# A change to a kernel

A Trainium2 kernel in raw Bass. Each change is traced through the code before it is run; then its result is given, and at the end why.

## The inputs

The reference program's inputs, by name, type and shape:

~~~text
x: float32 [2, 1024, 256]
ctx_1024: float32 [2, 77, 256]
fside_1x16xSxS2_0: float32 [1, 16, 1024, 77]
mask_Bx1x1xS2_ff0: float32 [2, 1, 1, 77]
L0_attn_Wq: float32 [256, 256]
L0_attn_Wk: float32 [256, 256]
L0_attn_Wv: float32 [256, 256]
L0_attn_Wff: float32 [256, 256]
L0_attn_bff: float32 [256]
L0_xattn_Wq: float32 [256, 1024]
L0_xattn_Wk: float32 [256, 1024]
L0_xattn_Wv: float32 [256, 1024]
L0_xattn_Wo: float32 [1024, 256]
L0_xattn_bo: float32 [256]
L0_ffn_ln_g: float32 [256]
L0_ffn_ln_b: float32 [256]
L0_ffn_attn_w: float32 [256, 256]
L0_ffn_attn_b: float32 [256]
L0_ffn_gate_w: float32 [256, 8]
L0_ffn_w1: float32 [8, 256, 1024]
L0_ffn_b1: float32 [8, 1024]
L0_ffn_w2: float32 [8, 1024, 256]
L0_ffn_b2: float32 [8, 256]
L0_ffn_next_w: float32 [256, 256]
L0_ffn_next_b: float32 [256]
L1_attn_adj_rows: int32 [32768]
L1_attn_adj_cols: int32 [32768]
L1_attn_adj_vals: float32 [32768]
L1_attn_wq: float32 [256, 64]
L1_attn_wk: float32 [256, 64]
L1_attn_wv_w: float32 [256, 256]
L1_attn_wv_b: float32 [256]
L1_attn_qkv_w: float32 [256, 1536]
L1_attn_out_w: float32 [512, 256]
L1_attn_out_b: float32 [256]
L1_attn_conv_w: float32 [8, 1, 33, 1]
L1_xattn_Wq: float32 [256, 1024]
L1_xattn_Wk: float32 [256, 1024]
L1_xattn_Wv: float32 [256, 1024]
L1_xattn_Wo: float32 [1024, 256]
L1_ffn_Wg: float32 [8, 256, 256]
L1_ffn_Wu: float32 [8, 256, 256]
L1_ffn_Wd: float32 [8, 256, 256]
L1_ffn_Wr: float32 [256, 8]
L1_ffn_temperature: float32 [1]
~~~

## The kernel

This version passes the check below. Parts that the changes do not touch are left out, as marked.

~~~python
from contextlib import ExitStack
import numpy as np
import concourse.bass as bass
from concourse import mybir
F32 = mybir.dt.float32
F32R = mybir.dt.float32r
BF16 = mybir.dt.bfloat16
I32 = mybir.dt.int32
ALU = mybir.AluOpType
ACT = mybir.ActivationFunctionType
AX = mybir.AxisListType.X
class Signal:
# ... lines 13 to 26 left out
    def wait_ge(self, signal, n):
        self.wait_value(signal, signal.base + n * signal.step)
# ... lines 29 to 76 left out
    def over(self, name, first, skip, shape, dt=F32R):
        return self.nc.alloc_sbuf_tensor_at(name, shape, dt, offset=self.places[first] + skip)
def mm(pe, o, l, r, first=True, last=True):
# ... lines 80 to 99 left out
class Edges:
# ... lines 101 to 114 left out
        self.PL = sb(c, "e_PL", [128, 4])
# ... lines 116 to 192 left out
    def edges_sp(self, sp):
        A = self.K.A
# ... lines 195 to 234 left out
    def lot_dve(self, v, i):
        lot = slice(64 * i, 64 * i + 64)
# ... lines 237 to 278 left out
def stats_dve(K, v, var_dve, sd_act, before):
    SA = K.SA
# ... lines 281 to 294 left out
def stage_a(K, block):
# ... lines 296 to 334 left out
    ou_act, sel_pe, rb_dve, rq_dve, out_pe, out_dve, var_dve, sd_act, norm_done, xn_pe, xn_act = K.signals(11)
    E = K.edges
    ROOTS = (slice(0, 8), slice(8, 12), slice(12, 16))
    U = [(b, g4, qh) for b in range(2) for g4 in range(4) for qh in range(2)]
    def schedule():
# ... lines 340 to 374 left out
        for i in range(8):
            at(8, (9 + 2 * i if i < 4 else 9 + 3 * i), "out", 0, i)
            at(10, 2 * i + 2, "norm", i)
            at(10, 2 * i + 4, "turn", i)
        at(10, 0, "root", 0)
# ... lines 380 to 388 left out
        for u in range(16):
            for n in range(16):
# ... lines 391 to 406 left out
                if u:
                    if n == 3:
                        yield "spread", u - 1
                    if n == 7:
                        yield "recip", u - 1
                    if n == 11:
                        yield "scale", u - 1
# ... lines 414 to 425 left out
        yield "scale", 15
        for i in range(4):
            yield "out", 1, i
        yield "root", 1
        for i in range(4, 8):
            yield "out", 1, i
            yield "norm", 4 + i
            yield "turn", 4 + i
        yield "root", 2
        for i in range(12, 16):
            yield "norm", i
            yield "turn", i
# ... lines 438 to 440 left out
    for job in jobs:
        if job[0] in ("s", "out") or job[:3] == ("prep", 0, 0) or job == ("scale", 15):
            place[job] = 2 * (couples % 2)
            couples += 1
        elif job[0] in ("st", "xt", "prep", "prep_v", "turn", "ctx", "m") or job[0] == "sums":
# ... lines 446 to 456 left out
    def tensor(_):
        free = {}
# ... lines 459 to 461 left out
        for job in jobs:
# ... lines 463 to 471 left out
            elif kind == "prep":
                b, gi, half, which = a
                W = WP[which]
                src = slice(b * 1024 + half * 512, b * 1024 + half * 512 + 512)
# ... lines 476 to 481 left out
            elif kind == "prep_v":
                b, kt = a
                src = slice(b * 1024 + kt * 128, b * 1024 + kt * 128 + 128)
# ... lines 485 to 506 left out
            elif kind == "s":
# ... lines 508 to 514 left out
                for e in range(2):
                    rows = slice(64 * e, 64 * e + 48)
# ... lines 517 to 526 left out
            elif kind == "st":
# ... lines 528 to 533 left out
                rows = slice(64 * e, 64 * e + 64)
# ... lines 535 to 550 left out
            elif job == ("scale", 15):
# ... lines 552 to 555 left out
                free[bk] = (rb_dve, 2)
# ... lines 557 to 569 left out
            elif kind == "turn":
# ... lines 571 to 575 left out
    def vector(_):
# ... lines 577 to 586 left out
        for job in jobs:
            kind, *a = job
            bk = place.get(job)
            if kind == "prep":
                b, gi, half, which = a
                H, L = HL[2 * which], HL[2 * which + 1]
                cols = slice(half * 512, half * 512 + 512)
# ... lines 594 to 617 left out
            elif kind == "recip":
# ... lines 619 to 623 left out
            elif kind == "scale" and a[0] == 15:
# ... lines 625 to 627 left out
                for h in range(2):
                    cols = slice(256 * h, 256 * h + 256)
                    ins = v.e.reciprocal(RB[1][:, cols], bank(bk)[:, cols])
                    v.step(ins, rb_dve)
# ... lines 632 to 644 left out
            elif kind == "root":
                r, = a
                v.wait_ge(sd_act, r + 1)
                v.step(v.e.reciprocal(K.SA[:, ROOTS[r], 8], K.SA[:, ROOTS[r], 9]))
            elif kind == "norm":
                t, = a
                standard(K, v, t, X[:, t, :]).then_inc(*norm_done.up())
    def stack(q, k, part):
# ... lines 653 to 657 left out
        S, parts = ((QS, (0, 1, 0)), (KS, (2, 2, 3)))[part % 2]
        e, r = divmod(part // 2, 3)
        rows = slice(64 * (k % 2) + 32 * e, 64 * (k % 2) + 32 * e + 32)
        dma(q, S[i][64 * e + 16 * r:64 * e + 16 * r + 16, :, :], HL[parts[r]][rows, :]).then_inc(*stack_in[i].up())
    def scalar(_):
        s.wait_ge(eps_pool, 1)
        for job in jobs:
            kind, *a = job
            bk = place.get(job)
            if kind in ("xt", "turn"):
                i, = a
                s.wait_ge(xt_pe if kind == "xt" else xn_pe, i + 1)
                if kind == "turn":
# ... lines 671 to 674 left out
            elif kind == "prep":
                b, gi, half, which = a
                cols = slice(half * 512, half * 512 + 512)
# ... lines 678 to 703 left out
            elif kind == "st":
# ... lines 705 to 711 left out
                s.e.activation(PB[t % NP][:, e, :], bank(bk), ACT.Exp, scale=1.0 / 16).then_inc(*st_act.up())
# ... lines 713 to 725 left out
            elif kind == "root":
                r, = a
                s.wait_ge(var_dve, r + 1)
                s.e.activation(K.SA[:, ROOTS[r], 9], K.SA[:, ROOTS[r], 7], ACT.Sqrt,
                               bias=K.epsc[:, 0:1]).then_inc(*sd_act.up())
    def gpsimd(_):
# ... lines 732 to 745 left out
        for job in jobs:
# ... lines 747 to 761 left out
            elif kind == "scale" and a[0] < 15:
# ... lines 763 to 769 left out
    def sync(_):
# ... lines 771 to 773 left out
        def load(n, W, landed):
            dma(sp, W, A[n].rearrange("(c p) n -> p c n", p=128)).then_inc(*landed.up())
        load_x(0)
        load_x(1)
        load("L0_attn_WqT", WL[0], wq_in)
        load("L0_attn_WkT", WL[1], wk_in)
        load("L0_attn_WvT", WV[:, :, :], wv_in)
# ... lines 781 to 784 left out
        for job in jobs:
# ... lines 786 to 791 left out
            elif kind == "weights":
                for k in (6, 7):
                    sp.wait_ge(stack_in[k % 3], 12 * (k // 3 + 1))
                K.W0.load(sp, A, "k", "L0_xattn_Wk")
                K.W0.load(sp, A, "q", "L0_xattn_Wq")
# ... lines 797 to 828 left out
            elif kind == "recip":
# ... lines 830 to 841 left out
class Weights:
# ... lines 843 to 845 left out
    def load(self, sp, A, which, name):
        if which in "qk":
            W, landed = (self.WQ, self.wq_in) if which == "q" else (self.WK, self.wk_in)
            for k in range(2):
                dma(sp, W[k], A[name][128 * k:128 * k + 128, :]).then_inc(*landed.up())
        else:
            W, landed = (self.WV, self.wv_in) if which == "v" else (self.WO, self.wo_in)
            dma(sp, W, A[name].rearrange("(c p) n -> p c n", p=128)).then_inc(*landed.up())
def stage_ctx(K, block, pre, scale, W, first):
# ... lines 855 to 888 left out
    groups = [slice(0, 6), slice(6, 12), slice(12, 16)]
# ... lines 890 to 892 left out
    def schedule():
# ... lines 894 to 905 left out
        for i in range(16 + lag):
# ... lines 907 to 915 left out
            if first:
                if 6 <= i < 9:
                    yield "xt", 2 * i - 12
                if 1 <= i < 17:
                    yield "turn", i - 1
# ... lines 921 to 925 left out
            else:
# ... lines 927 to 932 left out
                if 1 <= i < 17:
                    yield "turn", i - 1
                if 4 < i < 20 and i % 4 == 1:
                    yield "root", (i - 5) // 4
                if 5 < i < 20 and i % 4 == 2:
                    yield "norm", (i - 6) // 4
# ... lines 939 to 955 left out
    def tensor(_):
        K.behind(pe)
        free = {}
# ... lines 959 to 961 left out
        for job in jobs:
# ... lines 963 to 1026 left out
            elif kind == "turn":
# ... lines 1028 to 1069 left out
    def vector(_):
        K.behind(v)
        for job in jobs:
# ... lines 1073 to 1144 left out
            elif kind == "xt" and first:
                i, = a
                cols = slice(128 * i, 128 * i + 128)
# ... lines 1148 to 1151 left out
            elif kind == "norm":
                q, = a
                four = slice(4 * (q % 2), 4 * (q % 2) + 4)
# ... lines 1155 to 1159 left out
    def scalar(_):
        K.behind(s)
        for job in jobs:
# ... lines 1163 to 1184 left out
            elif kind == "exp":
                i, = a
                ss = SS[i % 2]
                if first:
                    s.wait_ge(sub_dve, 3 * (i + 1))
                    s.e.activation(ss[:, :, :], ss[:, :, :], ACT.Exp, scale=scale).then_inc(*exp_act.up())
# ... lines 1191 to 1196 left out
            elif kind == "turn":
# ... lines 1198 to 1212 left out
            elif kind == "root":
                q, = a
                four = slice(4 * (q % 2), 4 * (q % 2) + 4)
# ... lines 1216 to 1231 left out
    def sync(_):
# ... lines 1233 to 1237 left out
        if first:
            dma(sp, K.ZB[:, :], A["L0_xattn_bo"].rearrange("(o d) -> o d", o=1).broadcast_to([128, 256])).then_inc(*bo_in.up())
            W.load(sp, A, "v", "L0_xattn_Wv")
            W.load(sp, A, "o", "L0_xattn_Wo")
# ... lines 1242 to 1263 left out
        else:
            K.experts.load_router(sp, A)
            for e in range(2):
                K.experts.load(sp, A, e)
    K.run(block, tensor, vector, scalar, gpsimd, sync)
    c.close()
def stage_c(K, block):
    A, X, XT, ident, bank = K.A, K.X, K.XT, K.ident, K.bank
    pe, v, s, g, sp = K.pe, K.dve, K.act, K.pool, K.sp
    E = K.edges
    c = ExitStack()
    sb = K.sb
    NP = 5
    QH = [sb(c, f"c_QH{i}", [128, 512], F32R) for i in range(3)]
    QL = [sb(c, f"c_QL{i}", [128, 512], F32R) for i in range(3)]
    KH = [sb(c, f"c_KH{i}", [128, 1024], F32R) for i in range(2)]
    KL = [sb(c, f"c_KL{i}", [128, 1024], F32R) for i in range(2)]
    MR = [sb(c, f"c_MR{i}", [128, 512], F32R) for i in range(3)]
    ON = sb(c, "c_ON", [128, 128], F32R)
    VV = sb(c, "c_VV", [128, 8, 1024])
    OT = K.OT
    PB = [sb(c, f"c_P{i}", [128, 2, 512]) for i in range(NP)]
    AC = [sb(c, f"c_AC{i}", [128, 2, 512]) for i in range(2)]
    SR = sb(c, "c_SR", [128, 512])
    SQ = sb(c, "c_SQ", [128, 8])
    RQ = sb(c, "c_RQ", [128, 8])
    RB = [sb(c, f"c_RB{i}", [128, 512]) for i in range(2)]
    W0 = K.W0
    MX = sb(c, "c_MX", [128, 2, 2, 4, 2])
    MM = sb(c, "c_MM", [128, 8])
    MT = sb(c, "c_MT", [8, 2, 128], F32R)
    split_w = K.over("c_WS", "LS", 0, [128, 2, 2, 2, 128])
    WS = [[split_w[:, w, part, :, :] for part in range(2)] for w in range(2)]
    XH = [K.coarse[:, k, :] for k in range(2)]
    WOF, WVF = K.fine[0][:, :, :], K.over("c_WVF", "b_WV", 0, [128, 2, 1024])[:, :, :]
    mdram = K.nc.dram_tensor("c_m", [2, 8, 128], F32R, kind="Internal").ap()
    sdram = K.nc.dram_tensor("c_s", [2, 512], F32, kind="Internal").ap()
    rdram = K.nc.dram_tensor("c_r", [128, 8], F32, kind="Internal").ap()
    m_out = [K.landing() for _ in range(2)]
    m_in = [K.landing() for _ in range(2)]
    s_out, s_in, r_out, r_in = [K.landing() for _ in range(4)]
    fill_pool, ws_act, ws_dve = K.signals(3)
    fine_in, wo_in = [K.landing() for _ in range(2)]
    k_pe, kh_act, kl_dve, q_pe, qh_act, ql_dve = K.signals(6)
    smax_pe, smax_dve, mrow_dve, mrow_pe, mt_dve = K.signals(5)
    st_pe, st_act, pv_pe, acc_dve, acc_pool, sum_pe, sr_act, rq_dve, rb_dve, ou_act, ot_pool = K.signals(11)
    xv_pe, xv_act, v_pe, v_act, v_dve = K.signals(5)
# ... lines 1311 to 1319 stand in the diff
        for w in (1, 0):
            yield "coarse", 0, w
            yield "fine", 0, w
        yield "prep_k", 0, 0
        yield "prep_q", 0
        yield "prep_k", 0, 1
        yield "prep_q", 1
        for b in range(2):
            yield "turn_x", b, 0
            for kt in range(8):
                if kt < 7:
                    yield "turn_x", b, kt + 1
                yield "prep_v", b, kt
                if kt < 6:
                    yield "send", 2
                if b == 0:
                    yield "s", 0, kt
                    if kt >= 4:
                        yield "s", 1, kt - 4
            for w in (1, 0):
                yield "coarse", 8 * b + 1, w
                yield "fine", 8 * b + 1, w
            if b:
                yield "fetch", 2
            if b == 0:
                yield "row", 0
                yield "m", 0
            else:
                for t in range(8):
                    yield "out", t
                    if t % 2:
                        yield "send", 1
                yield "root", 0
            for w in range(16 * b, 16 * b + 16):
                first = w == 16 * b
                for n in range(8):
                    yield "st", w, n
                    if n == 5 and w + 1 < W:
                        yield "m", w + 1
                    if w in (16, 17) and n in (2, 3):
                        for t in range(2):
                            yield "norm", 4 * (w - 16) + 2 * (n - 2) + t
                    if w % 2 and w % 16 != 15 and w // 2 + 2 < 16:
                        if n in (2, 3):
                            yield "coarse", w // 2 + 2, 3 - n
                        if n == 4:
                            yield "fine", w // 2 + 2, 1
                            yield "fine", w // 2 + 2, 0
                    if 3 <= n < lead(w) + 3:
                        yield "add", w, n - 3
                    if n - 1 > lead(w):
                        yield "acc", w, n - 1
                    if n == 0 and not first:
                        yield "acc", w - 1, 7
                    if w in (17, 18) and n % 2 == 0:
                        yield "turn", 4 * (w - 17) + n // 2
                    if n == 1 and not first and w - 2 >= 16 * b:
# ... lines 1377 to 1382 stand in the diff
                        continue
                    ahead = w + 1 if n < 4 else w + 2
                    if ahead < W:
                        yield "s", ahead, (n + 3) % 8
                    if n in (1, 7) and w % 2 == 0 and w + 2 < W:
                        yield "prep_k", w // 2 + 1, n // 7
                    if n == 3 - w % 2 * 2 and w + 2 < W:
                        yield "prep_q", w + 2
                    if n > 1:
                        yield "pv", w, n - 3
                    elif not first:
                        yield "pv", w - 1, 6
                        yield "turn_ou", w - 1
                    if n == 5 and not first:
                        yield "sum", w - 1
                    if ahead < W:
# ... lines 1399 to 1405 stand in the diff
            w = 16 * b + 15
            yield "add", w, 5
# ... lines 1408 to 1432 stand in the diff
    def tensor(_):
        K.behind(pe)
        free = {}
        def bank_free(bk):
            if bk in free:
                pe.wait_ge(*free[bk])
        def product(w, P, bk, src):
            b = P // 8
            pe.wait_ge(ws_dve, 2 * P + 2 - w)
            if b:
                pe.wait_ge(fine_in, 2 if P > 8 else 1)
            fine = WVF if P > 8 else WOF
            high, low = WS[w]
            parts = [(W, part, k) for k in range(2) for W, part in (
                (high, XH[k][:, src]), (low, XH[k][:, src]), (high, fine[:, k, src.start - 1024 * b:src.stop - 1024 * b]))]
            for q, (W, part, k) in enumerate(parts):
                ins = mm(pe, bank(bk), W[:, k, :], part, q == 0, q == 5)
            return ins
        for job in jobs:
            kind, *a = job
            if kind == "prep_k":
                P, half = a
                b, p = divmod(P, 8)
                bk = prep_bank(P, True)
                src = slice(b * 1024 + half * 512, b * 1024 + half * 512 + 512)
                bank_free(bk)
                product(1, P, bk, src).then_inc(*k_pe.up())
                free[bk] = (kl_dve, nth[job])
            elif kind == "prep_q":
                w, = a
                b, u = divmod(w, 16)
                p, qh = divmod(u, 2)
                bk = prep_bank(w // 2, False)
                src = slice(b * 1024 + qh * 512, b * 1024 + qh * 512 + 512)
                bank_free(bk)
                product(0, w // 2, bk, src).then_inc(*q_pe.up())
                free[bk] = (ql_dve, w + 1)
            elif kind == "s":
                w, j = a
                P = w // 2
                kh, qt = divmod(j, 4)
                pe.wait_ge(qh_act, w + 1)
                pe.wait_ge(kh_act, 2 * P + kh + 1)
                bank_free(0)
                for h in range(2):
                    rows = slice(64 * h, 64 * h + 64)
                    ins = mm(pe, bank(h), QH[w % 3][rows, qt * 128:qt * 128 + 128],
                             KH[P % 2][rows, 512 * kh:512 * kh + 512])
                ins.then_inc(*smax_pe.up())
                free[0] = (smax_dve, nth[job])
            elif kind == "m":
                w, = a
                pe.wait_ge(mrow_dve, w + 1)
                bank_free(7)
                pe.e.transpose(bank(7)[0:8, 0:128], MM[:, :], ident[:, :]).then_inc(*mrow_pe.up())
                free[7] = (mt_dve, w + 1)
            elif kind == "st":
                w, kt = a
                P, t = w // 2, 8 * w + kt
                bk = 2 + 2 * (t % 2)
                cols = slice(kt * 128, kt * 128 + 128)
                pe.wait_ge(ql_dve, w + 1)
                pe.wait_ge(kl_dve, 2 * P + kt // 4 + 1)
                bank_free(bk)
                bank_free(bk + 1)
                for i, (left, right) in enumerate(((KH[P % 2][:, cols], QH[w % 3]), (KH[P % 2][:, cols], QL[w % 3]),
                                                   (KL[P % 2][:, cols], QH[w % 3]), (ON[:, :], MR[w % 3]))):
                    if i == 3:
                        pe.wait_ge(m_in[w % 2], 2 * (w // 2 + 1))
                    for h in range(2):
                        rows = slice(64 * h, 64 * h + 64)
                        ins = mm(pe, bank(bk + h), left[rows, :], right[rows, :], i == 0, i == 3)
                ins.then_inc(*st_pe.up())
                free[bk] = free[bk + 1] = (st_act, t + 1)
            elif kind == "pv":
                w, kt = a
                b, u = divmod(w, 16)
                p, t = u // 2, 8 * w + kt
                pe.wait_ge(st_act, t + 2)
                pe.wait_ge(v_act, 8 * (b + 1))
                pe.wait_ge(v_dve, 8 * (b + 1))
                if kt == 0:
                    bank_free(6)
                for i in range(2):
                    for h in range(2):
                        ins = mm(pe, bank(6)[64 * h:64 * h + 64, :], VV[:, kt + i, 128 * p + 64 * h:128 * p + 64 * h + 64],
                                 PB[(t + i) % NP][:, h, :], kt + i == 0, kt + i == 7)
                ins.then_inc(*pv_pe.up())
                free[6] = (ou_act, w + 1)
# ... lines 1522 to 1534 stand in the diff
                bank_free(bk)
                transposed(K, pe, X, 8 * b + kt, bk, xv_pe)
                free[bk] = (xv_act, nth[job])
            elif kind == "prep_v":
                b, kt = a
                xk = halves(K.LS[:, kt % 4, :])
                pe.wait_ge(xv_act, nth[job])
                for h in range(2):
                    bk = 2 + 2 * (kt % 2) + h
                    bank_free(bk)
                    mm(pe, bank(bk), xk[:, 0, :], W0.WV[:, 0, 512 * h:512 * h + 512], True, False)
                    mm(pe, bank(bk), xk[:, 1, :], W0.WV[:, 1, 512 * h:512 * h + 512], False, True).then_inc(*v_pe.up())
                    free[bk] = (v_dve if h else v_act, nth[job])
            elif kind == "out":
                t, = a
                bk = 2 + t % 4
                pe.wait_ge(ot_pool, 16 * (t // 8) + 15 + t % 8 // 4)
                pe.wait_ge(wo_in, 1)
                bank_free(bk)
                for p in range(8):
                    ins = mm(pe, bank(bk)[:, 0:256], OT[:, p, t % 8 * 128:t % 8 * 128 + 128], W0.WO[:, p, :], p == 0, p == 7)
                ins.then_inc(*wo_pe.up())
                free[bk] = (wo_dve, t + 1)
            elif kind == "turn":
                t, = a
                bk = turn_bank(t)
                bank_free(bk)
                pe.wait_ge(norm_done, t + 1)
                transposed(K, pe, X, t, bk, xt_pe)
                free[bk] = (xt_act, t + 1)
    def prep_bank(P, key):
        return 7 if P or key else 6
    def weight(w, P, k):
        return (W0.WQ, W0.WK)[w][k][:, P % 8 * 128:P % 8 * 128 + 128]
    def vector(_):
        K.behind(v)
        for job in jobs:
            kind, *a = job
            if kind == "fine":
                P, w = a
                v.wait_ge(ws_act, 2 * P + 2 - w)
                for k in range(2):
                    ins = tt(v, WS[w][1][:, k, :], weight(w, P, k), WS[w][0][:, k, :].bitcast(F32), ALU.subtract)
                ins.then_inc(*ws_dve.up())
            elif kind == "prep_k":
                P, half = a
                cols = slice(half * 512, half * 512 + 512)
# ... lines 1582 to 1591 left out
                v.e.reduce_max(MX[:, w % 2, :, qt, kh], bank(0, 2).rearrange("p (h n) -> p h n", h=2), AX,
                               negate=True).then_inc(*smax_dve.up())
            elif kind == "add":
                w, more = a
                t = 8 * w + more
                v.wait_ge(st_act, t + 2)
                if more:
                    v.wait_ge(acc_dve, leads(w) + more)
                elif w > 1:
                    v.wait_ge(sum_pe, w - 1)
                tt(v, AC[w % 2][:, :, :], (AC[w % 2] if more else PB[t % NP])[:, :, :], PB[(t + 1) % NP][:, :, :],
                   ALU.add).then_inc(*acc_dve.up())
            elif kind == "row":
                w, = a
                v.wait_ge(smax_dve, nth["s", w, 7])
                if w:
                    v.wait_ge(mrow_pe, w)
                red(v, MM[:, :], MX[:, w % 2, :, :, :].rearrange("p h q k -> p (h q) k"), ALU.min).then_inc(*mrow_dve.up())
            elif kind == "m":
                w, = a
                v.wait_ge(mrow_pe, w + 1)
                if w > 1:
                    v.wait_ge(m_out[w % 2], w // 2)
                v.e.tensor_copy(MT[:, w % 2, :], bank(7)[0:8, 0:128]).then_inc(*mt_dve.up())
            elif kind == "sum" and direct(a[0]):
                w, = a
                v.wait_ge(sum_pe, w + 1)
                v.wait_ge(ot_pool, w - 1)
                v.e.reciprocal(RB[w % 2][:, :], bank(7)).then_inc(*rb_dve.up())
            elif kind == "recip":
                w, = a
                v.wait_ge(s_in, chained(w))
                if chained(w) > 1:
                    v.wait_ge(r_out, chained(w) - 1)
                v.e.reciprocal(RQ[:, :], SQ[:, :]).then_inc(*rq_dve.up())
            elif kind == "prep_v":
                b, kt = a
                v.wait_ge(v_pe, 2 * nth[job])
                if b:
                    v.wait_ge(pv_pe, 64)
                v.e.tensor_copy(VV[:, kt, 512:1024], bank(3 + 2 * (kt % 2))).then_inc(*v_dve.up())
            elif kind == "out":
                t, = a
                v.wait_ge(wo_pe, t + 1)
                tt(v, X[:, t, :], bank(2 + t % 4)[:, 0:256], X[:, t, :], ALU.add).then_inc(*wo_dve.up())
                v.wait_ge(wo_dve, t + 1)
# ... lines 1638 to 1644 stand in the diff
                v.wait_ge(sd_act, r + 1)
                v.step(v.e.reciprocal(K.SA[:, ROOTS[r], 8], K.SA[:, ROOTS[r], 9]))
            elif kind == "norm":
                t, = a
                standard(K, v, t, X[:, t, :]).then_inc(*norm_done.up())
                v.wait_ge(norm_done, t + 1)
                v.step(v.e.bn_stats(K.SA[:, t, 0:6], X[:, t, :]))
                v.e.bn_aggr(K.SA[:, t, 6:8], K.SA[:, t, 0:6]).then_inc(*stat_dve.up())
    def scalar(_):
        K.behind(s)
        for job in jobs:
            kind, *a = job
            if kind == "coarse":
                P, w = a
                if P and w:
                    s.wait_ge(k_pe, 2 * P)
                elif P:
                    s.wait_ge(q_pe, 2 * P)
                if P % 8 == 1:
                    s.wait_ge(v_pe, 16 * (P // 8 + 1))
                for k in range(2):
                    ins = s.e.copy(WS[w][0][:, k, :], weight(w, P, k))
                ins.then_inc(*ws_act.up())
            elif kind == "prep_k":
                P, half = a
                cols = slice(half * 512, half * 512 + 512)
                s.wait_ge(k_pe, nth[job])
                if P > 1:
                    s.wait_ge(st_pe, 16 * (P - 1))
                s.e.copy(KH[P % 2][:, cols], bank(prep_bank(P, True))).then_inc(*kh_act.up())
            elif kind == "prep_q":
                w, = a
                s.wait_ge(q_pe, w + 1)
                if w > 2:
                    s.wait_ge(st_pe, 8 * (w - 2))
                s.e.copy(QH[w % 3][:, :], bank(prep_bank(w // 2, False))).then_inc(*qh_act.up())
            elif kind == "st":
                w, kt = a
                t = 8 * w + kt
                s.wait_ge(st_pe, t + 1)
                if t >= NP:
                    s.wait_ge(pv_pe, (t - NP) // 2 + 1)
                    s.wait_ge(*added(t - NP))
                s.e.activation(PB[t % NP][:, :, :].rearrange("p h n -> p (h n)"), bank(2 + 2 * (t % 2), 2), ACT.Exp,
                               scale=0.125).then_inc(*st_act.up())
            elif kind == "turn_ou":
# ... lines 1691 to 1699 left out
            elif kind == "sum" and not direct(a[0]):
                w, = a
                s.wait_ge(sum_pe, w + 1)
                if chained(w) > 1:
                    s.wait_ge(s_out, 2 * (chained(w) - 1))
                s.e.copy(SR[:, :], bank(7)).then_inc(*sr_act.up())
            elif kind == "turn_x":
                b, kt = a
                s.wait_ge(xv_pe, nth[job])
                if kt < 4:
                    s.wait_ge(q_pe, 16 * b + 2)
                if nth[job] > 4:
                    s.wait_ge(v_pe, 2 * (nth[job] - 4))
                s.e.copy(halves(K.LS[:, kt % 4, :]), halves(bank(6 + kt % 2)[:, 0:256])).then_inc(*xv_act.up())
            elif kind == "prep_v":
                b, kt = a
                s.wait_ge(v_pe, 2 * nth[job] - 1)
                if b:
                    s.wait_ge(pv_pe, 64)
                s.e.copy(VV[:, kt, 0:512], bank(2 + 2 * (kt % 2))).then_inc(*v_act.up())
            elif kind == "root":
                r, = a
                s.wait_ge(var_dve, r + 1)
                s.e.activation(K.SA[:, ROOTS[r], 9], K.SA[:, ROOTS[r], 7], ACT.Sqrt,
                               bias=K.epsc[:, 0:1]).then_inc(*sd_act.up())
            elif kind == "turn":
                t, = a
                s.wait_ge(xt_pe, t + 1)
                s.e.copy(XT[:, :, t * 128:t * 128 + 128], halves(bank(turn_bank(t))[:, 0:256])).then_inc(*xt_act.up())
    def gpsimd(_):
        K.behind(g)
        g.step(g.e.memset(ON[:, :].bitcast(F32), 1.0))
        for i in range(3):
            g.step(g.e.memset(MR[i][:, :].bitcast(F32), 0.0), fill_pool)
        for job in jobs:
            kind, *a = job
            if kind == "send":
                E.send(g, a[0])
            elif kind == "acc":
                w, kt = a
                t = 8 * w + kt
                g.wait_ge(st_act, t + 1)
                g.wait_ge(acc_dve, leads(w + 1))
                g.step(tt(g, AC[w % 2][:, :, :], AC[w % 2][:, :, :], PB[t % NP][:, :, :], ALU.add), acc_pool)
            elif kind == "scale":
                w, = a
                b, u = divmod(w, 16)
# ... lines 1747 to 1753 stand in the diff
                g.step(tt(g, ot, ot, RB[w % 2][:, :], ALU.mult), ot_pool)
    def sync(_):
        K.behind(sp)
        for job in jobs:
            kind, *a = job
            if kind == "m":
                w, = a
                sp.wait_ge(mt_dve, w + 1)
                dma(sp, mdram[w % 2], MT[:, w % 2, :]).then_inc(*m_out[w % 2].up())
                sp.wait_ge(m_out[w % 2], w // 2 + 1)
                sp.wait_ge(fill_pool, 3)
                if w > 2:
                    sp.wait_ge(st_pe, 8 * (w - 2))
                for h in range(2):
                    dma(sp, MR[w % 3][64 * h:64 * h + 1, :],
                        mdram[w % 2][4 * h:4 * h + 4, :].rearrange("j q -> (j q)").rearrange("(o n) -> o n", o=1)).then_inc(
                        *m_in[w % 2].up())
            elif kind == "fetch":
                n, = a
                if n == 1:
                    sp.wait_ge(q_pe, 18)
                    dma(sp, W0.WO, A["L0_xattn_Wo"].rearrange("(c p) n -> p c n", p=128)).then_inc(*wo_in.up())
                else:
                    sp.wait_ge(K.fine_out, 1)
                    if n:
                        sp.wait_ge(v_pe, 32)
                    else:
                        sp.wait_ge(q_pe, 16)
                    dma(sp, WVF if n else WOF, K.fdram).then_inc(*fine_in.up())
            elif kind == "spread":
                w, = a
                sp.wait_ge(sr_act, chained(w))
                for h in range(2):
                    dma(sp, sdram[h:h + 1, :], SR[64 * h:64 * h + 1, :]).then_inc(*s_out.up())
                sp.wait_ge(s_out, 2 * chained(w))
                if chained(w) > 1:
                    sp.wait_ge(rq_dve, chained(w) - 1)
                dma(sp, SQ[:, :], sdram.rearrange("h (p k) -> (h p) k", k=8)).then_inc(*s_in.up())
            elif kind == "recip":
                w, = a
                sp.wait_ge(rq_dve, chained(w))
                dma(sp, rdram, RQ[:, :]).then_inc(*r_out.up())
                sp.wait_ge(r_out, chained(w))
                if w > 1:
                    sp.wait_ge(ot_pool, w - 1)
                for h in range(2):
# ... lines 1800 to 1806 left out
def stage_f(K, block):
# ... lines 1808 to 1812 left out
    AW = sb(c, "f_AW", [128, 2, 256])
# ... lines 1814 to 1824 left out
    aw_in, cr_in, rows_in, nw_in, ahead_in = [K.landing() for _ in range(5)]
# ... lines 1826 to 1832 left out
    SA = K.SA
    by_half = SA[:, :, :].rearrange("p (m e) n -> p m e n", m=2)
    tiles = [e + 8 * m for e in range(8) for m in range(2)]
    LATE = (slice(0, 6), slice(6, 8))
    def schedule():
        for i in range(20):
            if i < 16:
                yield "turn", i
# ... lines 1841 to 1844 left out
        for e in range(8):
# ... lines 1846 to 1855 left out
            if e == 6:
                yield "root", 0
            for m in range(2):
                yield "o", e, m
        yield "root", 1
# ... lines 1861 to 1865 left out
    def tensor(_):
# ... lines 1867 to 1869 left out
        for job in jobs:
            kind, *a = job
            if kind == "turn":
# ... lines 1873 to 1877 left out
            elif kind == "a":
# ... lines 1879 to 1881 left out
                pe.wait_ge(aw_in, 1)
                if t > 1:
                    pe.wait_ge(a_dve, t - 1)
                mm(pe, bank(bk)[:, 0:256], XT[:, 0, 128 * t:128 * t + 128], AW[:, 0, :], True, False)
                mm(pe, bank(bk)[:, 0:256], XT[:, 1, 128 * t:128 * t + 128], AW[:, 1, :], False, True).then_inc(*a_pe.up())
# ... lines 1887 to 1935 left out
    def vector(_):
        K.behind(v)
        def norm(i):
# ... lines 1939 to 1945 left out
        for i in range(3):
            norm(i)
        v.wait_ge(cc_pe, 1)
        v.e.tensor_copy(CC[:, :], bank(0)[:, 0:84]).then_inc(*cc_dve.up())
        norm(3)
        for job in jobs:
            kind, *a = job
            if kind == "a":
# ... lines 1954 to 1961 left out
                if t + 4 < 16:
                    norm(t + 4)
# ... lines 1964 to 1974 left out
            elif kind == "root":
# ... lines 1976 to 2015 left out
        a, b = 8 * m + first, 8 * m + last
        return v.e.tensor_reduce(K.ahead.XL[:, :, 8 * a:8 * b],
                                 XT[:, :, 128 * a:128 * b].rearrange("p c (m l) -> p c m l", l=16), AX, ALU.add)
    def scalar(_):
        K.behind(s)
        s.e.activation(SA[:, :, 9], SA[:, :, 7], ACT.Sqrt, bias=K.epsc[:, 0:1]).then_inc(*sd_act.up())
        s.wait_ge(cc_dve, 1)
        for job in jobs:
            kind, *a = job
            if kind == "turn":
                i, = a
                s.wait_ge(nt_pe, i + 1)
                for k in range(2):
                    s.e.activation(XT[:, k, i * 128:i * 128 + 128], bank(2 + i % 2)[:, 128 * k:128 * k + 128], ACT.Identity,
                                   bias=CC[:, 82 + k:83 + k], scale=CC[:, 80 + k:81 + k]).then_inc(*nt_act.up())
            elif kind == "turn_g":
                t, = a
                s.wait_ge(gt_pe, t + 1)
                s.e.copy(GT[:, :, t * 128:t * 128 + 128], halves(bank(6 + t % 2)[:, 0:256])).then_inc(*gt_act.up())
            elif kind == "h":
                e, f = a
                n = 8 * e + f
                s.wait_ge(h_pe, n + 1)
                if e > 1:
                    s.wait_ge(y_pe, 2 * (e - 1))
                s.e.activation(HT[e % 2][:, f, :], bank(f % 3)[:, 0:256], ACT.Gelu,
                               bias=CC[:, 8 * e + f:8 * e + f + 1]).then_inc(*h_act.up())
            elif kind == "o":
                e, m = a
                i = e + 8 * m
                s.wait_ge(o_dve, 2 * e + m + 1)
                s.e.activation(TM[:, i % 4, :], TM[:, i % 4, :], ACT.Gelu).then_inc(*gelu_act.up())
            elif kind == "root":
                r, = a
                es = LATE[r]
                s.wait_ge(var_dve, r + 1)
                s.e.activation(by_half[:, :, es, 9], by_half[:, :, es, 7], ACT.Sqrt, bias=K.epsc[:, 0:1]).then_inc(*root_act.up())
            elif kind == "xt":
                n, = a
                i = tiles[n]
                s.wait_ge(xt_pe, n + 1)
                s.e.copy(XT[:, :, i * 128:i * 128 + 128], halves(bank(xt_bank(n))[:, 0:256])).then_inc(*xt_act.up())
    def gpsimd(_):
        K.behind(g)
        K.edges.send(g, 44)
    def sync(_):
# ... lines 2062 to 2072 stand in the diff
            if e > 1:
                sp.wait_ge(y_pe, 2 * (e - 1))
            dma(sp, W1[e % 2][:, :, :], A["L0_ffn_w1"][e].rearrange("(c p) n -> p c n", p=128)).then_inc(*w1_in[e % 2].up())
            dma(sp, W2[e % 2][:, :, :], A["L0_ffn_w2"][e].rearrange("(c p) n -> p c n", p=128)).then_inc(*w2_in[e % 2].up())
            if e == 1:
                load("L0_ffn_next_w", NW[:, :, :], nw_in)
            if e == 3:
                K.ahead.load(sp, A, ahead_in)
    K.run(block, tensor, vector, scalar, gpsimd, sync)
    c.close()
class Ahead:
    def __init__(self, K, c):
        sb = K.sb
        self.WA = sb(c, "d_WA", [128, 2, 1536])
        self.WOUT = sb(c, "d_WOUT", [128, 4, 256])
        self.WVW = sb(c, "d_WVW", [128, 2, 256])
        self.WQK = sb(c, "d_WQK", [128, 2, 128])
        self.TT = sb(c, "d_TT", [128, 8, 160])
        self.VBB = sb(c, "d_VBB", [128, 256])
        self.OBB = sb(c, "d_OBB", [128, 256])
        self.XL = sb(c, "d_XL", [128, 2, 128])
        self.K = K
    def load(self, sp, A, landed):
        for name, W in (("L1_attn_qkv_w", self.WA[:, :, :]), ("L1_attn_wv_w", self.WVW[:, :, :]),
                        ("L1_attn_out_w", self.WOUT[:, :, :]), ("L1_attn_wq", self.WQK[:, :, 0:64]),
                        ("L1_attn_wk", self.WQK[:, :, 64:128])):
            dma(sp, W, A[name].rearrange("(c p) n -> p c n", p=128)).then_inc(*landed.up())
        dma(sp, self.TT[:, :, :], A["conv_toeplitz"]).then_inc(*landed.up())
        dma(sp, self.VBB[:, :], row(self.K, "L1_attn_wv_b")).then_inc(*landed.up())
        dma(sp, self.OBB[:, :], row(self.K, "L1_attn_out_b")).then_inc(*landed.up())
def stage_d(K, block, W1, tiles):
    A, X, XT, bank = K.A, K.X, K.XT, K.bank
    pe, v, s, g, sp = K.pe, K.dve, K.act, K.pool, K.sp
    adj = K.edges.adj
    H = K.ahead
    WA, WOUT, WVW, WQK, TT, VBB, OBB, XL = [t[:, :, :] for t in (H.WA, H.WOUT, H.WVW, H.WQK, H.TT)] + [
        H.VBB[:, :], H.OBB[:, :], H.XL[:, :, :]]
    c = ExitStack()
    sb = K.sb
    VV = sb(c, "d_VV", [128, 8, 512])
    EN = sb(c, "d_EN", [128, 16, 256])
    VB = sb(c, "d_VB", [128, 16, 256])
    al = sb(c, "d_al", [128, 2, 8])
    c2 = ExitStack()
    AJ = sb(c2, "d_AJ", [128, 8, 1024])
    ET = sb(c2, "d_ET", [128, 2, 1024])
# ... lines 2119 to 2242 left out
    def tensor(_):
        K.behind(pe)
        free = {}
# ... lines 2246 to 2248 left out
        def product(o, left, right, done):
            for p in range(4):
                for h in range(2):
                    rows = slice(64 * h, 64 * h + 64)
                    ins = mm(pe, o[rows, p, :], left[rows, p, :], right[rows, p, :])
            ins.then_inc(*done.up())
        for job in jobs:
# ... lines 2256 to 2275 left out
            elif kind == "a2":
                pe.wait_ge(l_act, 2)
                for bp in range(8):
                    b, p = divmod(bp, 4)
                    for h in range(2):
                        rows = slice(64 * h, 64 * h + 64)
# ... lines 2282 to 2408 left out
            elif kind == "o":
# ... lines 2410 to 2413 left out
                for h in range(2):
                    rows = slice(64 * h, 64 * h + 64)
# ... lines 2416 to 2465 left out
    def vector(_):
# ... lines 2467 to 2469 left out
        for h in range(2):
            rows = slice(64 * h, 64 * h + 64)
            v.e.tensor_copy(M["I4"][rows, :, :],
                            K.ident[rows, 64 * h:64 * h + 64].unsqueeze(1).broadcast_to([64, 4, 64])).then_inc(*i4_dve.up())
        for job in jobs:
# ... lines 2475 to 2480 left out
            elif kind == "l":
# ... lines 2482 to 2484 left out
                for h in range(2):
                    rows = slice(64 * h, 64 * h + 64)
# ... lines 2487 to 2612 left out
    def scalar(_):
        K.behind(s)
        for job in jobs:
# ... lines 2616 to 2621 left out
            elif kind == "l":
                w, = a
                s.wait_ge(l_pe, w + 1)
                s.e.activation(LL[w][:, :, :], bank(w).rearrange("p (a n) -> p a n", a=4), ACT.Copy,
                               scale=1.0 / 16 if w else 1.0 / 128).then_inc(*l_act.up())
# ... lines 2627 to 2633 left out
            elif kind == "m":
                w, k = a
                s.wait_ge(m_pe, nth[job])
                s.e.activation(MM[w][:, k, :], bank(bk), ACT.Copy, scale=1.0 if w else 0.125).then_inc(*m_act.up())
# ... lines 2638 to 2641 left out
            elif kind == "zT":
                it, = a
                s.wait_ge(zT_pe, it + 1)
                s.e.activation(M["zT"][:, :, :], high(1), ACT.Copy, scale=0.25).then_inc(*zT_act.up())
# ... lines 2646 to 2682 left out
    def gpsimd(_):
# ... lines 2684 to 2687 left out
        for h in range(2):
            rows = slice(64 * h, 64 * h + 64)
# ... lines 2690 to 2695 left out
    def sync(_):
        K.behind(sp)
        sp.wait_ge(m_pe, 4)
        W1.load(sp, A, "o", "L1_xattn_Wo")
# ... lines 2700 to 2706 left out
        W1.load(sp, A, "v", "L1_xattn_Wv")
        sp.wait_ge(e_pe, 8)
        W1.load(sp, A, "k", "L1_xattn_Wk")
        W1.load(sp, A, "q", "L1_xattn_Wq")
# ... lines 2711 to 2714 left out
def stage_gate(K, block, EN, VB, al):
# ... lines 2716 to 2735 left out
    def vector(_):
        K.behind(v)
        def roots(k):
            tiles = slice(8 * k, 8 * k + 8)
# ... lines 2740 to 2775 left out
    def scalar(_):
        K.behind(s)
        for i in range(16):
# ... lines 2779 to 2781 left out
            s.e.activation(sg, VB[:, i, :], ACT.Sigmoid, scale=al[:, 1, i % 8:i % 8 + 1]).then_inc(*sig_act.up())
            s.wait_ge(sig_act, i + 1)
            s.e.activation(sg, sg, ACT.Square).then_inc(*sq_act.up())
        for k in range(2):
            tiles = slice(8 * k, 8 * k + 8)
            s.wait_ge(var_dve, k + 1)
            s.e.activation(SA[:, tiles, 9], SA[:, tiles, 7], ACT.Sqrt, bias=K.epsc[:, 0:1]).then_inc(*sd_act.up())
            if k == 0:
                s.wait_ge(rs_dve, 1)
                for i in range(8):
                    s.e.activation(X[:, i, :], X[:, i, :], ACT.Identity, bias=NM[:, i:i + 1],
                                   scale=SA[:, i, 8:9]).then_inc(*x_act.up())
# ... lines 2794 to 2811 left out
class Experts:
# ... lines 2813 to 2822 left out
    def load(self, sp, A, e):
        for w, n in enumerate(("L1_ffn_Wg", "L1_ffn_Wu", "L1_ffn_Wd")):
            dma(sp, self.raw[e % 2][:, w, :, :], A[n][e].rearrange("(c p) n -> p c n", p=128)).then_inc(*self.w_in[e % 2].up())
# ... lines 2826 to 2834 left out
def stage_h(K, block, out):
# ... lines 2836 to 2858 left out
    def schedule():
# ... lines 2860 to 2867 left out
        for n in range(33):
# ... lines 2869 to 2887 left out
            if n == 26:
                yield "norm", 0
        yield "norm", 1
# ... lines 2891 to 2961 left out
    def vector(_):
        K.behind(v)
        for job in jobs:
# ... lines 2965 to 3012 left out
            elif kind == "norm":
# ... lines 3014 to 3029 left out
    def scalar(_):
        K.behind(s)
        for job in jobs:
# ... lines 3033 to 3042 left out
            elif kind == "bumps":
# ... lines 3044 to 3046 left out
                s.e.activation(r3("w"), r3("dist"), ACT.Exp, scale=-1.0 / 0.1).then_inc(*w_act.up())
                s.e.activation(r3("fb"), r3("dist"), ACT.Exp, scale=-1.0 / 0.3).then_inc(*fb_act.up())
# ... lines 3049 to 3060 left out
            elif kind == "norm":
# ... lines 3062 to 3066 left out
                if k:
                    s.wait_ge(nm_dve, 1)
                    for i in (13, 15):
                        s.e.activation(X[:, i, :], X[:, i, :], ACT.Identity, bias=NM[:, i - 12:i - 11],
                                       scale=SA[:, i, 8:9]).then_inc(*x_act.up())
# ... lines 3072 to 3076 left out
    def sync(_):
        K.behind(sp)
        for e in range(2, 8):
            sp.wait_ge(wl_dve, split["split_w", e - 2, 2])
            Q.load(sp, A, e)
# ... lines 3082 to 3141 left out
def kernel(**inputs):
# ... lines 3143 to 3146 left out
    for name in inputs:
        if name in _UNUSED:
            continue
        if name == "L1_attn_conv_w":
# ... lines 3151 to 3156 left out
            A["conv_toeplitz"] = nc.dram_tensor("in_conv", a.shape, F32, kind="ExternalInput").ap()
# ... lines 3158 to 3166 left out
        A[key] = nc.dram_tensor(f"in_{key}", a.shape, mybir.dt.from_np(a.dtype), kind="ExternalInput").ap()
# ... lines 3168 to 3171 left out
~~~

## The check

Each version is built for the chip and then run in the instruction-level simulator with its race detector on. The run must end, and the outputs must be finite and agree with the reference within bounds. A version can fail by a data race, a semaphore race, a deadlock, NaN or inf, wrong values, a read of memory that it has not written, or a refusal by the build. The simulator fills memory that was never written with NaN and refuses most reads of bytes that still belong to an earlier tile.

## Change 1, to the kernel above

~~~diff
--- before.py
+++ after.py
@@ -1311,9 +1311,9 @@
     wo_pe, wo_dve, var_dve, sd_act, norm_done, stat_dve, xt_pe, xt_act = K.signals(8)
     W = 32
     def direct(w):
-        return w % 16 == 15
+        return w % 16 == 15 or w == 30
     def lead(w):
-        return 7 if direct(w) else 2
+        return 7 if w % 16 == 15 else 2
     def leads(w):
         return sum(map(lead, range(w)))
     def schedule():
@@ -1377,6 +1377,8 @@
                         yield "recip", w - 2
                     if n == 4 and not first and w - 2 >= 16 * b:
                         yield "scale", w - 2
+                    if n == 7 and w == 31:
+                        yield "scale", 30
                     if n == 6 and w in (13, 15):
                         yield "fetch", w // 14
                     if n % 2 == 0:
@@ -1399,7 +1401,7 @@
                         yield "s", ahead, (n + 4) % 8
                     if n == 3 and w + 1 < W:
                         yield "row", w + 1
-                    if n == 7 and not first:
+                    if n == 7 and not first and not direct(w - 1):
                         yield "spread", w - 1
                     if n in (1, 3, 5):
                         yield "send", 1
@@ -1408,25 +1410,31 @@
             yield "add", w, 6
             yield "pv", w, 6
             yield "turn_ou", w
-            yield "recip", w - 1
+            if b:
+                yield "out", 8
+            else:
+                yield "recip", w - 1
             yield "sum", w
-            yield "scale", w - 1
+            if not b:
+                yield "scale", w - 1
             yield "scale", w
-        for i in range(12):
-            if i < 8:
-                yield "out", 8 + i
-            if i in (3, 7):
-                yield "root", 1 + i // 4
-            if i >= 4:
-                yield "norm", 4 + i
-                yield "turn", 4 + i
-    ROOTS = (slice(0, 8), slice(8, 12), slice(12, 16))
+        for t in range(9, 18):
+            if t < 16:
+                yield "out", t
+            if t < 17:
+                yield "root", t - 8
+                yield "norm", t - 1
+            if t > 9:
+                yield "turn", t - 2
+    ROOTS = (slice(0, 8), *(slice(t, t + 1) for t in range(8, 16)))
     def turn_bank(t):
         return 7 if t < 8 else 6 + t % 2
     jobs = list(schedule())
     nth = numbered(jobs)
     def chained(w):
-        return w + 1 - (w + 1) // 16
+        return w + 1 - directs(w)
+    def directs(w):
+        return sum(map(direct, range(w + 1)))
     def added(t):
         w, n = divmod(t, 8)
         return (acc_dve, leads(w) + max(n, 1)) if n <= lead(w) else (acc_pool, 7 * w - leads(w) + n - lead(w))
@@ -1522,13 +1530,13 @@
             elif kind == "sum":
                 w, = a
                 pe.wait_ge(acc_dve, leads(w + 1))
-                if not direct(w):
+                if lead(w) < 7:
                     pe.wait_ge(acc_pool, 7 * (w + 1) - leads(w + 1))
                 bank_free(7)
                 for h in range(2):
                     ins = mm(pe, bank(7)[64 * h:64 * h + 64, :], K.onesf[:, 0:64], AC[w % 2][:, h, :])
                 ins.then_inc(*sum_pe.up())
-                free[7] = (rb_dve, w // 16 + 1) if direct(w) else (sr_act, chained(w))
+                free[7] = (rb_dve, directs(w)) if direct(w) else (sr_act, chained(w))
             elif kind == "turn_x":
                 b, kt = a
                 bk = 6 + kt % 2
@@ -1638,7 +1646,7 @@
                 v.step(tt(v, X[:, t, :], X[:, t, :], K.ZB[:, :], ALU.add))
                 v.step(v.e.bn_stats(K.SA[:, t, 0:6], X[:, t, :]))
                 ins = v.e.bn_aggr(K.SA[:, t, 6:8], K.SA[:, t, 0:6])
-                if t in (7, 11, 15):
+                if t >= 7:
                     ins.then_inc(*var_dve.up())
             elif kind == "root":
                 r, = a
@@ -1747,7 +1755,7 @@
                 p, qh = divmod(u, 2)
                 ot = OT[:, p, qh * 512:qh * 512 + 512]
                 if direct(w):
-                    g.wait_ge(rb_dve, b + 1)
+                    g.wait_ge(rb_dve, directs(w))
                 else:
                     g.wait_ge(r_in, 2 * chained(w))
                 g.wait_ge(ou_act, w + 1)
@@ -2062,11 +2070,11 @@
         K.behind(sp)
         def load(name, W, landed):
             dma(sp, W, A[name].rearrange("(c p) n -> p c n", p=128)).then_inc(*landed.up())
-        load("L0_ffn_attn_w", AW[:, :, :], aw_in)
         dma(sp, CR[0:64, :], A["L0_ffn_b1"].rearrange("e (f p) -> (e f) p", p=128)).then_inc(*cr_in.up())
         dma(sp, CR[64:80, :], A["L0_ffn_b2"].rearrange("e (f p) -> (e f) p", p=128)).then_inc(*cr_in.up())
         dma(sp, CR[80:82, :], A["L0_ffn_ln_g"].rearrange("(f p) -> f p", p=128)).then_inc(*cr_in.up())
         dma(sp, CR[82:84, :], A["L0_ffn_ln_b"].rearrange("(f p) -> f p", p=128)).then_inc(*cr_in.up())
+        load("L0_ffn_attn_w", AW[:, :, :], aw_in)
         dma(sp, AB[:, :], row(K, "L0_ffn_attn_b")).then_inc(*rows_in.up())
         dma(sp, NBB[:, :], row(K, "L0_ffn_next_b")).then_inc(*rows_in.up())
         for e in range(8):
~~~

### Trace

1. The diff, hunk by hunk.
 - `direct`/`lead`: window 30 becomes direct; leads stay 7 for windows 15 and 31, else 2.
 - Loop schedule: `"scale", 30` at w=31, n=7.
 - `"spread", w - 1` is skipped for a direct window.
 - Tail: for b=1, `"out", 8` replaces `recip 30`, and the late `scale 30` goes; outs 9 to 15 now run with a root, norm and turn per tile. ROOTS gets nine entries; `chained` and `directs` are redefined.
 - PE `sum`: acc_pool guard, and `free[7]` on rb_dve.
 - DVE `out`: var_dve rises for every t >= 7.
 - Pool `scale`: rb_dve threshold.
 - stage_f: the AW load moves behind the four CR loads.

2. Counts. `directs` is 0 up to w=14, 1 for 15..29, 2 at 30, 3 at 31. `chained` is 15 at w=14, 16 at w=16, 29 at w=29. The old formula gives 15, 16 and 29 at those windows, so chained windows keep their thresholds. Spread runs for 0..14 and 16..29, which is 29 jobs. Recip is yielded at w=31, n=1 for 29, the last one. No sr_act, s_in, rq_dve or r_in wait asks above 29 windows' worth.

3. Does any handler still expect the chain for window 30? ACT's `sum` has `not direct(a[0])`, so SR is not written for it. DVE's `sum ... and direct` takes it instead. The printed sync handlers of the chain act on spread and recip jobs, and neither is yielded for 30. The chain is replaced whole.

4. PE `sum 30` comes at w=31, n=5. leads(31) = 31*2 + 5 = 67. The acc_pool wait is 7*31 - 67 = 150, and 30 windows give 5 pool adds each, 150. The last, `acc 30,7`, is yielded at w=31, n=0. Had the guard stayed `not direct(w)`, this wait would have vanished; `if lead(w) < 7` keeps it. Bank 7 was last used by `sum 29` at w=30, n=5, with `free[7] = (sr_act, 29)`, and ACT makes exactly 29 increments.

5. DVE `sum 30` waits sum_pe 31 and ot_pool 29, then writes RB[0] from bank 7. Could scale 28 still read RB[0]? ot_pool 29 means scales 0..28 are done, and scale 28 had itself waited for the r_in landing into RB[0]. Window 29's landing goes to RB[1]. At `sum 31`, ot_pool 30 covers scale 29's read of RB[1]. rb_dve goes 1, 2, 3 for windows 15, 30, 31; pool waits 1, 2, 3 and `free[7]` the same.

6. Can DVE stall the exponentials by waiting at `sum 30`? Before it, DVE has issued adds 31,0..2. ACT's exp 255 (n=7) reuses the slot of t=250, where `added` gives acc_dve 67+2 = 69, reached by add 31,1. Exps 253 and 254 need 68. PE needs only st_act 252 for pv 31,2 before sum 30. Pool scale 28 was yielded at w=30. There is no loop.

7. Pool `scale 30` follows scale 29 (n=4) in job order. It waits rb_dve 2 and ou_act 31; `turn_ou 30` is at w=31, n=1. ot_pool therefore still rises in window order: 30 for scale 29, 31 for scale 30, 32 for scale 31.

8. `out 8` ahead of `sum 31`. PE waits ot_pool 16+15+0 = 31, that is scale 30. Tiles 8..11 read OT columns 0..511, the qh=0 windows, the last of which is 30. Window 31 writes columns 512..1023 only, so turn_ou 31 and scale 31 are disjoint from the read. Tiles 12..15 ask for 32. The waits fit the new order.

9. Banks for it. out 8 takes bank 2; the last st there is t=254, so `free[2] = (st_act, 255)`, after ACT's read of banks 2 and 3. ACT reads banks 4 and 5 for exp 255, and PE's `pv 31,6`, ahead of out 8, already waits st_act 256; out 10 on bank 4 asks for 256 too. The Trainium skill states collisions per bank and quadrant, and these are different banks. out 12 on bank 2 waits wo_dve 9, the increment of out 8.

10. Does DVE `out 8` before DVE `sum 31` close a circle? It needs wo_pe 9, PE's out 8, which needs scale 30, which needs DVE's earlier sum 30 and PE's earlier sum 30. PE's sum 31 needs acc_dve 74, and add 31,6 precedes out 8. Nothing points forward. Its write to X tile 8 follows PE's old turn_x read through wo_pe, since matmuls complete in program order as the Trainium skill's TensorE page states.

11. Tail roots. t=9 yields out 9, root 1, norm 8; t=10 yields out 10, root 2, norm 9, turn 8; t=16 yields root 8, norm 15, turn 14; t=17 yields turn 15. ROOTS[1] is tile 8 and ROOTS[8] tile 15. var_dve is 1 at tile 7, 2 at tile 8, 9 at tile 15; root r waits r+1. sd_act rises once per root, and DVE waits r+1 before the reciprocal. The single-tile slice is a [128,1] operand, at most one element per partition, legal.

12. Statistics hazards. `norm` reads the mean from the earlier bn_aggr: that write reached var_dve, ACT waited for it, and DVE waited sd_act, so the same-engine read is ordered. The restatistics of tile t in `norm` overwrite columns 0..7 after ACT's read of column 7 for that tile. ACT's next root touches another tile.

13. Turns. turn 8 uses bank 6 with `(ou_act, 32)`; turn 9 uses bank 7 with `(rb_dve, 3)`; later turns wait xt_act. PE turn 8 needs norm 8, which DVE does before out 10. ACT root 2 precedes its turn 8 and needs only out 9. All 16 tiles get norm and turn once, in order, so norm_done and xt_act match.

14. First half's tail. For b=0 the order is recip 14, sum 15, scale 14, scale 15, as before.

15. stage_f. AW has its own landing, PE still has `pe.wait_ge(aw_in, 1)` ahead of its reads, and the load is still after `K.behind(sp)`. CR has its own landing of four copies. The reorder is only issue order.

16. The turn_ou body and the end of sync's recip are left out and unchanged; nothing printed makes them depend on the altered counts. The riskiest new access is DVE's write of RB[0] for window 30, closed by `v.wait_ge(ot_pool, w - 1)`; next is the early out 8, closed by ot_pool 31 and st_act 255. No fault was found, so the forecast is a pass.

Verdict before the run: it passes the check (chance of passing: 92 in 100).

### Result

The version passed the check. It also gave the right result on a Trainium2 chip.

## Why change 1 passed

A near version failed with a data race:

~~~text
RaceCondition: Single-core race (core 0)
READ(c_AC0) without proper synchronization with prior op WRITE(c_AC0) which is Pool instruction #694, but this READ is only synchronized with Pool instructions through #693.
Prior Instruction I-17531 :  PL TensorTensor wait:S[s31]>=264 out=[dt.float32@c_AC0_set:[[1024, 128], [1, 1024]]] in=[dt.float32@c_AC0_set:[[1024, 128], [1, 1024]], dt.float32@c_P2_set:[[1024, 128], [1, 1024]]] op=AluOpType.add  update:S[s34]++1
[cut]
~~~

From that version to this one:

~~~diff
--- before.py
+++ after.py
@@ -1531,5 +1531,5 @@
                 w, = a
                 pe.wait_ge(acc_dve, leads(w + 1))
-                if not direct(w):
+                if lead(w) < 7:
                     pe.wait_ge(acc_pool, 7 * (w + 1) - leads(w + 1))
                 bank_free(7)
~~~

Window 30 now takes its reciprocal straight from bank 7, so `direct(30)` is true, but its lead stays 2. Pool therefore still makes five of its adds into `AC[0]`. The place most easily broken is PE's `sum 30`, which reads `AC[0]`. Its wait on `acc_dve` covers only the Vector adds. The Pool adds are covered by `pe.wait_ge(acc_pool, 7 * (w + 1) - leads(w + 1))`, here 217 - 67 = 150, which is thirty windows of five adds. The guard `if lead(w) < 7:` keeps that wait.

The near version had `if not direct(w):`, which skips it for window 30. The message names a Pool add with `c_AC0` and `c_P2`. That fits `acc 30,7`: t = 247, slot 247 % 5 = 2. The reader is likely the matmul of `sum 30`; the message does not name it. "Only synchronized ... through #693" also fits. `pv 31,2` waits `st_act` 252, whose exp 251 waited `acc_pool` 149, so the add of `acc 30,6` was ordered and the last one was not.

The rule comes from the code and the message: the consumer must wait, itself or through another engine's wait, for every engine that writes the accumulator. Windows 15 and 31 have no Pool adds, so they need no such wait.

The trace in hindsight. The forecast was right. Step 4 decided it: it computed 150 and said that under `not direct(w)` "this wait would have vanished", which is what the near version's run shows. The result settles, for the simulator, the doubts of steps 5, 6, 8 and 10 about `RB[0]`, the stall at `sum 30` and the early `out 8`. The correct result of the chip run is separate evidence. Step 16 rested on left-out lines for the `turn_ou` body and the end of sync's `recip`, and said so. The trace ranked the `RB[0]` write as the riskiest access, though the `acc_pool` guard is the one that the near version's run shows failing.

To carry over. When a flag that stood for two properties is split, as `direct` was from `lead`, check each guard for which property it really needs; a wait on a second engine's adds must follow whether that engine still adds.
